# A change to a kernel

A Trainium2 kernel in Tile. Each change is traced through the code before it is run; then its result is given, and at the end why.

## The inputs

The reference program's inputs, by name, type and shape:

~~~text
L0_attn_x: float32 [8, 512, 256]
L0_attn_w_gate: float32 [256, 4]
L0_attn_w_q: float32 [256, 128]
L0_attn_w_k: float32 [4, 256, 128]
L0_attn_w_v: float32 [4, 256, 256]
L0_attn_w_gk1: float32 [4, 256, 16]
L0_attn_w_gk2: float32 [4, 16, 128]
L0_attn_b_gk: float32 [4, 128]
L0_attn_w_ks: float32 [256, 128]
L0_attn_w_vs: float32 [256, 256]
L0_attn_w_gk1s: float32 [256, 16]
L0_attn_w_gk2s: float32 [16, 128]
L0_attn_b_gks: float32 [128]
L0_attn_w_g: float32 [256, 256]
L0_attn_w_o: float32 [256, 256]
L0_attn_norm_w: float32 [64]
L0_ffn_Ws: float32 [256, 8]
L0_ffn_bs: float32 [8]
L0_ffn_W1: float32 [8, 256, 1024]
L0_ffn_b1: float32 [8, 1024]
L0_ffn_W2: float32 [8, 1024, 256]
L0_ffn_b2: float32 [8, 256]
~~~

## The kernel

This version passes the check below. Parts that the changes do not touch are left out, as marked.

~~~python
from contextlib import ExitStack
import concourse.bass as bass
import concourse.tile as tile
from concourse import mybir
from concourse._compat import with_exitstack
F32 = mybir.dt.float32
I32 = mybir.dt.int32
AF = mybir.ActivationFunctionType
ALU = mybir.AluOpType
AX = mybir.AxisListType
P = 128
B, S, D = 8, 512, 256
NC = S // P
NT = B * NC
N = B * S
H, HK, HV = 4, 32, 64
DK, DV = H * HK, H * HV
M = 4
# ... lines 19 to 25 stand in the diff
K = N // E
NJ = K // P
NF = F // P
ROW = D + E
# ... lines 30 to 41 stand in the diff
    ("i16", 16),
    ("i32", 32),
    ("token", NT),
]
_AT, _W = {}, 0
for _name, _n in _WIDTHS:
    _AT[_name] = (_W, _W + _n)
    _W += _n
def _constants():
# ... lines 51 to 65 stand in the diff
        "i16": np.tile(np.arange(16)[None, :], (P, 1)),
# ... lines 67 to 73 stand in the diff
    tc: tile.TileContext,
    x,
    w_gate,
    w_q,
    w_k,
    w_v,
    w_gk1,
    w_gk2,
    b_gk,
    w_ks,
    w_vs,
    w_gk1s,
    w_gk2s,
    b_gks,
    w_g,
    w_o,
    norm_w,
    Ws,
    bs,
    W1,
    b1,
# ... lines 95 to 101 stand in the diff
    PSUM = bass.MemoryType.PSUM
    out_rows = out.rearrange("b s d -> (b s) d")
    cpool = ctx.enter_context(tc.tile_pool(name="cpool", bufs=1))
    dpool = ctx.enter_context(tc.tile_pool(name="dpool", bufs=1, space=bass.MemoryType.DRAM))
    mm = ctx.enter_context(tc.tile_pool(name="mm", bufs=6, space=PSUM))
    acc = ctx.enter_context(tc.tile_pool(name="acc", bufs=2, space=PSUM))
    def bank(name):
# ... lines 109 to 116 stand in the diff
    ident, ones = C("ident"), C("ones")
    mhalf = cpool.tile([P, H * NC], F32, name="mhalf")
    nc.gpsimd.memset(mhalf, -0.5)
    rows = dpool.tile([N, ROW], F32, name="rows")
    rows_v = rows.rearrange("(n p) f -> p n f", p=P)
    prob = cpool.tile([P, E, NT], F32, name="prob")
    nc.scalar.preload_act_table_set("natural_log_exp_and_others")
    def inv_sqrt(pool, sums, scale, n, name):
        v = pool.tile([P, n], F32, tag="isq_v", name=f"isq_v_{name}")
        nc.vector.tensor_scalar(v, sums, scale, EPS, ALU.mult, ALU.add)
        r = pool.tile([P, n], F32, tag="isq_r", name=f"isq_r_{name}")
        nc.gpsimd.tensor_tensor(r, v, mhalf[:, :n], ALU.pow)
        return r
    def layernorm(pool, src, dst, name):
        st = pool.tile([P, NC, 6], F32, tag="ln_st", name=f"ln_st_{name}")
        mv = pool.tile([P, NC, 2], F32, tag="ln_mv", name=f"ln_mv_{name}")
        for c in range(NC):
            nc.vector.bn_stats(st[:, c, :], src[:, c, :])
            nc.vector.bn_aggr(mv[:, c, :], st[:, c, :])
        r = inv_sqrt(pool, mv[:, :, 1], 1.0, NC, f"ln_{name}")
        for c in range(NC):
            nc.vector.tensor_scalar(
                dst[:, c, 0:D], src[:, c, :], mv[:, c, 0:1], r[:, c : c + 1], ALU.subtract, ALU.mult
            )
    def transposed(dst, src, name):
        for k in range(2):
            tp = bank(f"tp_{name}_{k}")
            for c in range(NC):
                nc.tensor.transpose(tp[:, c * P : (c + 1) * P], src[:, c, k * P : (k + 1) * P], ident)
            if k == 0:
                nc.vector.tensor_copy(dst[:, k, :], tp)
            else:
                nc.scalar.copy(dst[:, k, :], tp)
    with ExitStack() as actx:
        wp = actx.enter_context(tc.tile_pool(name="wp", bufs=1))
        bp = actx.enter_context(tc.tile_pool(name="bp", bufs=2))
        sp = actx.enter_context(tc.tile_pool(name="sp", bufs=2))
        up = actx.enter_context(tc.tile_pool(name="up", bufs=2))
        xp = actx.enter_context(tc.tile_pool(name="xp", bufs=3))
        def load_x(b):
            t = xp.tile([P, NC, D], F32, tag="x", name=f"x_{b}")
            nc.sync.dma_start(out=t, in_=x[b].rearrange("(c p) d -> p c d", p=P))
            return t
        xs = {0: load_x(0)}
        wgate = wp.tile([P, 2, M], F32, name="wgate")
        nc.scalar.dma_start(out=wgate, in_=w_gate.rearrange("(k p) m -> p k m", p=P))
        wq = wp.tile([P, 2, DK], F32, name="wq")
        nc.scalar.dma_start(out=wq, in_=w_q.rearrange("(k p) f -> p k f", p=P))
        wgk1 = wp.tile([P, 2, NS, LOW], F32, name="wgk1")
        wgk2 = wp.tile([ONE_ROW + 1, NS, DK], F32, name="wgk2")
        nc.gpsimd.memset(wgk2, 0.0)
        wk = wp.tile([P, 2, NS, DK], F32, name="wk")
        wv = wp.tile([P, 2, NS + 1, DV], F32, name="wv")
        for m in range(NS):
            low, up2, bias = (w_gk1[m], w_gk2[m], b_gk[m : m + 1, :]) if m < M else (w_gk1s, w_gk2s, b_gks.unsqueeze(0))
            nc.scalar.dma_start(out=wgk1[:, :, m, :], in_=low.rearrange("(k p) r -> p k r", p=P))
            nc.scalar.dma_start(out=wgk2[m * LOW : (m + 1) * LOW, m, :], in_=up2)
            nc.scalar.dma_start(out=wgk2[ONE_ROW : ONE_ROW + 1, m, :], in_=bias)
        for m in range(NS):
            nc.sync.dma_start(
                out=wk[:, :, m, :], in_=(w_k[m] if m < M else w_ks).rearrange("(k p) f -> p k f", p=P)
            )
        for m in range(NS + 1):
            src = w_v[m] if m < M else w_vs if m == M else w_g
            nc.sync.dma_start(out=wv[:, :, m, :], in_=src.rearrange("(k p) f -> p k f", p=P))
        wo = wp.tile([P, 2, D], F32, name="wo")
        nc.scalar.dma_start(out=wo, in_=w_o.rearrange("(k p) f -> p k f", p=P))
        nw = wp.tile([P, 1], F32, name="nw")
        for i in range(P // HV):
            nc.scalar.dma_start(out=nw[i * HV : (i + 1) * HV, :], in_=norm_w.unsqueeze(1))
        nc.vector.tensor_scalar(wo, wo, nw, None, ALU.mult)
        wsel = wp.tile([P, 2, E], F32, name="wsel")
# ... lines 189 to 197 stand in the diff
        for t in low_t:
            nc.gpsimd.memset(t[ONE_ROW : ONE_ROW + 1, :], 1.0)
        n_used = 0
        for b in range(B):
# ... lines 202 to 210 stand in the diff
                for k in range(2):
                    nc.tensor.matmul(
                        lp[:, c * M : (c + 1) * M],
                        lhsT=xnT[:, k, c * P : (c + 1) * P],
                        rhs=wgate[:, k, :],
                        start=(k == 0),
                        stop=(k == 1),
                    )
            lg = sp.tile([P, NC, M], F32, tag="lg", name=f"lg_{b}")
            nc.vector.tensor_copy(lg.rearrange("p c m -> p (c m)"), lp[:, : NC * M])
            mx = sp.tile([P, NC], F32, tag="mx", name=f"mx_{b}")
            nc.vector.tensor_reduce(mx, lg, AX.X, ALU.max)
            ex = sp.tile([P, NC, M], F32, tag="ex", name=f"ex_{b}")
            nc.vector.tensor_tensor(ex, lg, mx.unsqueeze(2).to_broadcast([P, NC, M]), ALU.subtract)
            nc.scalar.activation(ex, ex, AF.Exp)
            other = lg.unsqueeze(2).to_broadcast([P, NC, M, M])
            own = lg.unsqueeze(3).to_broadcast([P, NC, M, M])
            ahead = sp.tile([P, NC, M, M], F32, tag="ahead", name=f"ahead_{b}")
            tie = sp.tile([P, NC, M, M], F32, tag="tie", name=f"tie_{b}")
            nc.vector.tensor_tensor(ahead, other, own, ALU.is_gt)
            nc.vector.tensor_tensor(tie, other, own, ALU.is_equal)
            lower = C("lower").unsqueeze(1).to_broadcast([P, NC, M * M])
            nc.vector.tensor_tensor(
                tie.rearrange("p c m j -> p c (m j)"), tie.rearrange("p c m j -> p c (m j)"), lower, ALU.mult
            )
            nc.vector.tensor_tensor(ahead, ahead, tie, ALU.add)
            sel = sp.tile([P, NC, M], F32, tag="sel", name=f"sel_{b}")
            nc.vector.tensor_reduce(sel, ahead, AX.X, ALU.add)
            nc.vector.tensor_scalar(sel, sel, 1.5, None, ALU.is_lt)
            later = sp.tile([P, NC, M], F32, tag="later", name=f"later_{b}")
            nc.vector.memset(later[:, NC - 1, :], 0.0)
            for c in range(NC - 2, -1, -1):
                nc.vector.tensor_tensor(later[:, c, :], later[:, c + 1, :], sel[:, c + 1, :], ALU.add)
            cp = bank(f"cp_{b}")
            nc.tensor.matmul(
                cp[:, : NC * M], lhsT=C("from_t"), rhs=sel.rearrange("p c m -> p (c m)"), start=True, stop=False
            )
            nc.tensor.matmul(cp[:, : NC * M], lhsT=ones, rhs=later.rearrange("p c m -> p (c m)"), start=False, stop=True)
            kept = sp.tile([P, NC, M], F32, tag="kept", name=f"kept_{b}")
            nc.vector.scalar_tensor_tensor(
                kept.rearrange("p c m -> p (c m)"),
                cp[:, : NC * M],
                CAP + 0.5,
                sel.rearrange("p c m -> p (c m)"),
                ALU.is_lt,
                ALU.mult,
            )
            kept16 = sp.tile([P, NC, M], F32, tag="kept16", name=f"kept16_{b}")
            nc.vector.tensor_scalar(kept16, kept, 1.0 / GATE_NORM, None, ALU.mult)
            rw = sp.tile([P, NC, M], F32, tag="rw", name=f"rw_{b}")
            nc.vector.tensor_tensor(rw, ex, sel, ALU.mult)
            tot = sp.tile([P, NC], F32, tag="tot", name=f"tot_{b}")
            nc.vector.tensor_reduce(tot, rw, AX.X, ALU.add)
            nc.vector.reciprocal(tot, tot)
            nc.vector.tensor_tensor(rw, rw, tot.unsqueeze(2).to_broadcast([P, NC, M]), ALU.mult)
            nc.vector.tensor_tensor(rw, rw, kept, ALU.mult)
# ... lines 267 to 285 stand in the diff
                    gp[: NS * LOW, :],
                    lhsT=wgk1[:, k].rearrange("p s r -> p (s r)"),
                    rhs=xnT[:, k, :],
                    start=(k == 0),
                    stop=(k == 1),
                )
            lowt = low_t[b % 2]
            nc.scalar.copy(lowt[: NS * LOW, :], gp[: NS * LOW, :])
            vals = bp.tile([P, NC, NS, DV], F32, tag="vals", name=f"vals_{b}")
            silu = bp.tile([P, NC, DV], F32, tag="silu", name=f"silu_{b}")
            for c in range(NC):
                for i in range(3):
                    vp = bank(f"vp_{b}_{c}_{i}")
                    for k in range(2):
                        nc.tensor.matmul(
                            vp,
                            lhsT=xnT[:, k, c * P : (c + 1) * P],
                            rhs=wv[:, k, 2 * i : 2 * i + 2, :],
                            start=(k == 0),
                            stop=(k == 1),
                        )
                    if i < 2:
                        for j in range(2):
                            m = 2 * i + j
                            nc.scalar.activation(
                                vals[:, c, m, :], vp[:, j * DV : (j + 1) * DV], AF.Copy, scale=kept[:, c, m : m + 1]
                            )
# ... lines 313 to 319 stand in the diff
            op = [acc.tile([P, 2, DV], F32, tag="acc", name=f"op_{b}_{i}") for i in range(NC // 2)]
            for m in range(NS):
                u = f"{b}_{m}"
                zp = bank(f"zp_{u}")
                for c in range(NC):
                    nc.tensor.matmul(
                        zp[:, c * P : (c + 1) * P],
                        lhsT=lowt[:, c * P : (c + 1) * P],
                        rhs=wgk2[:, m, :],
                        start=True,
                        stop=True,
                    )
                lz = up.tile([P, S], F32, tag="lz", name=f"lz_{u}")
                nc.scalar.activation(lz, zp, AF.Abs)
                nc.scalar.activation(lz, lz, AF.Exp, scale=-1.0)
                nc.scalar.activation(lz, lz, AF.Ln, bias=1.0)
                g = up.tile([P, NC, DK], F32, tag="g", name=f"g_{u}")
                gf = g.rearrange("p c f -> p (c f)")
                nc.vector.scalar_tensor_tensor(gf, zp, 0.0, lz, ALU.min, ALU.subtract)
                if m < M:
# ... lines 340 to 371 stand in the diff
                kn = up.tile([P, (NC - 1) * P], F32, tag="kn", name=f"kn_{u}")
                nc.scalar.copy(kn, tp[:, : (NC - 1) * P])
                state = [None]
                for c in range(NC - 1):
                    if c % 2 == 0:
# ... lines 377 to 402 stand in the diff
                        nc.tensor.matmul(
                            o[:, h * HV : (h + 1) * HV],
                            lhsT=a[:, h, :],
                            rhs=vals[:, c, m, h * HV : (h + 1) * HV],
                            start=(m == 0 and c % 2 == 0 and h == 0),
                            stop=(m == NS - 1 and c == 0 and h == H - 1),
                            skip_group_check=True,
                        )
# ... lines 411 to 417 stand in the diff
                            skip_group_check=True,
                        )
            ms = sp.tile([P, NC, H], F32, tag="ms", name=f"ms_{b}")
            for i in range(NC // 2):
                sq = up.tile([P, 2, DV], F32, tag="lz", name=f"sq_{b}_{i}")
                nc.scalar.activation(sq, op[i], AF.Square)
                nc.vector.tensor_reduce(
                    ms[:, 2 * i : 2 * i + 2, :].rearrange("p c h -> p (c h)"),
                    sq.rearrange("p c (h v) -> p (c h) v", h=H),
                    AX.X,
                    ALU.add,
                )
            ri = inv_sqrt(sp, ms.rearrange("p c h -> p (c h)"), 1.0 / HV, NC * H, f"o{b}")
            for i in range(NC // 2):
                og = up.tile([P, 2, DV], F32, tag="g", name=f"og_{b}_{i}")
                nc.vector.tensor_tensor(
                    og.rearrange("p c (h v) -> p (c h) v", h=H),
                    op[i].rearrange("p c (h v) -> p (c h) v", h=H),
                    ri[:, 2 * i * H : 2 * (i + 1) * H].unsqueeze(2).to_broadcast([P, 2 * H, HV]),
                    ALU.mult,
                )
                nc.gpsimd.tensor_tensor(og, og, silu[:, 2 * i : 2 * i + 2, :], ALU.mult)
                tp = bank(f"otp_{b}_{i}")
                for j in range(2):
                    for k in range(2):
                        nc.tensor.transpose(
                            tp[:, (2 * j + k) * P : (2 * j + k + 1) * P], og[:, j, k * P : (k + 1) * P], ident
                        )
                ot = up.tile([P, 4 * P], F32, tag="kt", name=f"ot_{b}_{i}")
                nc.scalar.copy(ot, tp)
                yp = bank(f"yp_{b}_{i}")
                for j in range(2):
                    for k in range(2):
                        nc.tensor.matmul(
                            yp[:, j * D : (j + 1) * D],
                            lhsT=ot[:, (2 * j + k) * P : (2 * j + k + 1) * P],
                            rhs=wo[:, k, :],
                            start=(k == 0),
                            stop=(k == 1),
                        )
# ... lines 458 to 466 stand in the diff
                for k in range(2):
                    nc.tensor.matmul(
                        rp[:, c * E : (c + 1) * E],
                        lhsT=xrT[:, k, c * P : (c + 1) * P],
                        rhs=wsel[:, k, :],
                        start=(k == 0),
                        stop=(k == 1),
                    )
            re = sp.tile([P, NC, E], F32, tag="re", name=f"re_{b}")
            nc.vector.tensor_tensor(
                re,
                rp[:, : NC * E].rearrange("p (c e) -> p c e", c=NC),
                bsel.unsqueeze(1).to_broadcast([P, NC, E]),
                ALU.add,
            )
            rm = sp.tile([P, NC], F32, tag="rm", name=f"rm_{b}")
            nc.vector.tensor_reduce(rm, re, AX.X, ALU.max)
            nc.vector.tensor_tensor(re, re, rm.unsqueeze(2).to_broadcast([P, NC, E]), ALU.subtract)
            nc.scalar.activation(re, re, AF.Exp)
            nc.vector.tensor_reduce(rm, re, AX.X, ALU.add)
            nc.vector.reciprocal(rm, rm)
            nc.vector.tensor_tensor(xr[:, :, D:], re, rm.unsqueeze(2).to_broadcast([P, NC, E]), ALU.mult)
            nc.vector.tensor_copy(prob[:, :, b * NC : (b + 1) * NC].rearrange("p e c -> p c e"), xr[:, :, D:])
            nc.sync.dma_start(out=rows_v[:, b * NC : (b + 1) * NC, :], in_=xr)
    tk = ctx.enter_context(tc.tile_pool(name="tk", bufs=1))
    lw = ctx.enter_context(tc.tile_pool(name="lw", bufs=3))
    fp = ctx.enter_context(tc.tile_pool(name="fp", bufs=2))
    yo = ctx.enter_context(tc.tile_pool(name="yo", bufs=4))
    def load_expert(e):
        w1 = lw.tile([P, 2, F], F32, tag="w1", name=f"w1_{e}")
        nc.sync.dma_start(out=w1, in_=W1[e].rearrange("(k p) f -> p k f", p=P))
        w2 = lw.tile([P, NF, D], F32, tag="w2", name=f"w2_{e}")
        nc.sync.dma_start(out=w2, in_=W2[e].rearrange("(k p) d -> p k d", p=P))
        return w1, w2
    weights = {e: load_expert(e) for e in range(2)}
    b1s = tk.tile([P, E, NF], F32, name="b1s")
    nc.scalar.dma_start(out=b1s, in_=b1.rearrange("e (k p) -> p e k", p=P))
    b2s = tk.tile([P, E, D], F32, name="b2s")
    nc.scalar.dma_start(out=b2s, in_=b2.partition_broadcast(P))
    thr = tk.tile([P, E], I32, name="thr")
    nc.vector.memset(thr, 0)
    for bit in range(29, -1, -1):
        cand = fp.tile([P, E], I32, tag="cand", name=f"cand_{bit}")
        nc.vector.tensor_scalar(cand, thr, 1 << bit, None, ALU.bitwise_or)
        ge = fp.tile([P, E, NT], F32, tag="ge", name=f"ge_{bit}")
        nc.vector.tensor_tensor(ge, prob, cand.bitcast(F32).unsqueeze(2).to_broadcast([P, E, NT]), ALU.is_ge)
        part = fp.tile([P, E], F32, tag="part", name=f"part_{bit}")
        nc.vector.tensor_reduce(part, ge, AX.X, ALU.add)
        cnt = bank(f"cnt_{bit}")
        nc.tensor.matmul(cnt[:, :E], lhsT=ones, rhs=part, start=True, stop=True)
        enough = fp.tile([P, E], I32, tag="enough", name=f"enough_{bit}")
        nc.vector.tensor_scalar(enough, cnt[:, :E], K - 0.5, None, ALU.is_ge)
        nc.vector.copy_predicated(thr, enough, cand)
    thr_b = thr.bitcast(F32).unsqueeze(2).to_broadcast([P, E, NT])
    hit = tk.tile([P, 2, E, NT], F32, name="hit")
    nc.vector.tensor_tensor(hit[:, 0], prob, thr_b, ALU.is_gt)
    nc.vector.tensor_tensor(hit[:, 1], prob, thr_b, ALU.is_equal)
    n_above = tk.tile([P, E], F32, name="n_above")
    nc.vector.tensor_reduce(n_above, hit[:, 0], AX.X, ALU.add)
    ap_ = bank("above")
    nc.tensor.matmul(ap_[:, :E], lhsT=ones, rhs=n_above, start=True, stop=True)
    rest = tk.tile([P, E], F32, name="rest")
    nc.vector.tensor_scalar(rest, ap_[:, :E], -1.0, float(K), ALU.mult, ALU.add)
    pre = tk.tile([P, 2 * E, NT], F32, name="pre0")
    nc.vector.memset(pre[:, :, 0:1], 0.0)
    nc.vector.tensor_copy(pre[:, :, 1:], hit.rearrange("p i e n -> p (i e) n")[:, :, : NT - 1])
    step = 1
    while step < NT:
        nxt = tk.tile([P, 2 * E, NT], F32, name=f"pre{step}")
        nc.vector.tensor_copy(nxt[:, :, :step], pre[:, :, :step])
        nc.vector.tensor_tensor(nxt[:, :, step:], pre[:, :, step:], pre[:, :, : NT - step], ALU.add)
        pre, step = nxt, 2 * step
    bp_ = bank("before")
    nc.tensor.matmul(bp_, lhsT=C("before_t"), rhs=hit.rearrange("p i e n -> p (i e n)"), start=True, stop=False)
    nc.tensor.matmul(bp_, lhsT=ones, rhs=pre.rearrange("p i n -> p (i n)"), start=False, stop=True)
    before = tk.tile([P, 2, E, NT], F32, name="before")
    nc.vector.tensor_copy(before.rearrange("p i e n -> p (i e n)"), bp_)
    rest_b = rest.unsqueeze(2).to_broadcast([P, E, NT])
    taken = tk.tile([P, E, NT], F32, name="taken")
    nc.vector.tensor_tensor(taken, before[:, 1], rest_b, ALU.is_lt)
    nc.vector.tensor_tensor(taken, taken, hit[:, 1], ALU.mult)
    nc.vector.tensor_tensor(taken, taken, hit[:, 0], ALU.add)
    place = tk.tile([P, E, NT], F32, name="place")
    nc.vector.tensor_tensor(place, before[:, 1], rest_b, ALU.min)
    nc.vector.tensor_tensor(place, place, before[:, 0], ALU.add)
    nc.vector.scalar_tensor_tensor(place, place, 1.0, taken, ALU.add, ALU.mult)
    place_i = tk.tile([P, E, NT], I32, name="place_i")
    nc.vector.tensor_scalar(place_i, place, -1.0, None, ALU.add)
    place_a = tk.tile([P, E, NT], I32, name="place_a")
    nc.vector.tensor_scalar(place_a, place_i, 5, None, ALU.arith_shift_right)
    place_b = tk.tile([P, E, NT], I32, name="place_b")
    nc.vector.tensor_scalar(place_b, place_i, 31, None, ALU.bitwise_and)
    who = bank("who")
    for n in range(NT):
        oa = fp.tile([P, E, 16], F32, tag="oa", name=f"oa_{n}")
        nc.vector.tensor_tensor(
            oa,
            place_a[:, :, n : n + 1].to_broadcast([P, E, 16]),
            C("i16").unsqueeze(1).to_broadcast([P, E, 16]),
# ... lines 566 to 568 left out
        nc.vector.tensor_scalar(oa, oa, cst[:, lo : lo + 1], None, ALU.mult)
        ob = fp.tile([P, E, 32], F32, tag="ob", name=f"ob_{n}")
        nc.vector.tensor_tensor(
            ob,
            place_b[:, :, n : n + 1].to_broadcast([P, E, 32]),
            C("i32").unsqueeze(1).to_broadcast([P, E, 32]),
# ... lines 575 to 584 left out
    nc.vector.tensor_tensor(
        own_e,
        who[:, : E * 32].rearrange("p (e b) -> p e b", e=E),
        C("expert").unsqueeze(2).to_broadcast([P, E, 32]),
        ALU.mult,
    )
    sprd = bank("sprd")
    nc.tensor.matmul(
        sprd[:, : E * 32], lhsT=C("spread"), rhs=own_e.rearrange("p e b -> p (e b)"), start=True, stop=True
    )
    pick = tk.tile([P, E, 8, NJ], F32, name="pick")
    for e in range(E):
        nc.vector.tensor_tensor(
            pick[:, e],
            sprd[:, e * 32 : (e + 1) * 32].rearrange("p (q j) -> p q j", q=8),
            C("eighth").unsqueeze(2).to_broadcast([P, 8, NJ]),
            ALU.mult,
        )
    idx_f = tk.tile([P, E, NJ], F32, name="idx_f")
    nc.vector.tensor_reduce(idx_f, pick.rearrange("p e q j -> p e j q"), AX.X, ALU.add)
    idx = tk.tile([P, E * NJ], I32, name="idx")
    nc.vector.tensor_copy(idx, idx_f.rearrange("p e j -> p (e j)"))
    def gather(e):
        xg = fp.tile([P, NJ, ROW], F32, tag="xg", name=f"xg_{e}")
        for j in range(NJ):
            i = e * NJ + j
            nc.gpsimd.indirect_dma_start(
                out=xg[:, j, :],
                out_offset=None,
                in_=rows,
                in_offset=bass.IndirectOffsetOnAxis(ap=idx[:, i : i + 1], axis=0),
            )
        return xg
    xgs = {0: gather(0)}
    for e in range(E):
        if e + 2 < E:
            weights[e + 2] = load_expert(e + 2)
        if e + 1 < E:
            xgs[e + 1] = gather(e + 1)
        w1, w2 = weights.pop(e)
        xg = xgs.pop(e)
        xgT = fp.tile([P, 2, K], F32, tag="xgT", name=f"xgT_{e}")
        transposed(xgT, xg, f"e{e}")
        hT = fp.tile([P, NF, K], F32, tag="hT", name=f"hT_{e}")
        for f in range(NF):
            hp = bank(f"hp_{e}_{f}")
            for k in range(2):
                nc.tensor.matmul(
                    hp, lhsT=w1[:, k, f * P : (f + 1) * P], rhs=xgT[:, k, :], start=(k == 0), stop=(k == 1)
                )
            nc.scalar.activation(hT[:, f, :], hp, AF.Gelu_apprx_tanh, bias=b1s[:, e, f : f + 1])
        for j in range(NJ):
            yp = bank(f"eyp_{e}_{j}")
            for f in range(NF):
                nc.tensor.matmul(
                    yp[:, :D],
                    lhsT=hT[:, f, j * P : (j + 1) * P],
                    rhs=w2[:, f, :],
                    start=(f == 0),
                    stop=(f == NF - 1),
                )
            y = yo.tile([P, D], F32, tag="y", name=f"y_{e}_{j}")
            nc.vector.tensor_tensor(y, yp[:, :D], b2s[:, e, :], ALU.add)
            nc.vector.tensor_scalar(y, y, xg[:, j, D + e : D + e + 1], None, ALU.mult)
            i = e * NJ + j
            nc.gpsimd.indirect_dma_start(
                out=out_rows,
                out_offset=bass.IndirectOffsetOnAxis(ap=idx[:, i : i + 1], axis=0),
                in_=y,
                in_offset=None,
                compute_op=ALU.add,
            )
_INS = [
    "L0_attn_x",
    "L0_attn_w_gate",
    "L0_attn_w_q",
    "L0_attn_w_k",
    "L0_attn_w_v",
    "L0_attn_w_gk1",
    "L0_attn_w_gk2",
    "L0_attn_b_gk",
    "L0_attn_w_ks",
    "L0_attn_w_vs",
    "L0_attn_w_gk1s",
    "L0_attn_w_gk2s",
    "L0_attn_b_gks",
    "L0_attn_w_g",
    "L0_attn_w_o",
    "L0_attn_norm_w",
    "L0_ffn_Ws",
    "L0_ffn_bs",
    "L0_ffn_W1",
    "L0_ffn_b1",
    "L0_ffn_W2",
    "L0_ffn_b2",
]
_OUTS = [((B, S, D), "float32")]
def kernel(**inputs):
    import numpy as _np
    import concourse.bacc as _bacc
# ... lines 685 to 692 stand in the diff
        a = _np.ascontiguousarray(a)
        arrays[f"in_{name}_dram"] = a
        args.append(nc.dram_tensor(f"in_{name}_dram", a.shape, _mybir.dt.from_np(a.dtype), kind="ExternalInput").ap())
    for i, (shape, dtype) in enumerate(_OUTS):
        dt = _mybir.dt.from_np(_np.dtype(dtype))
        args.append(nc.dram_tensor(f"out_{i}_dram", shape, dt, kind="ExternalOutput").ap())
    with _tile.TileContext(nc) as tc:
        kernel_body(tc, *args)
    r = _run(nc, [arrays], core_ids=[0])
    return r.results[0]["out_0_dram"]
~~~

## The check

Each version is built for the chip and then run in the instruction-level simulator with its race detector on. The run must end, and the outputs must be finite and agree with the reference within bounds. A version can fail by a data race, a semaphore race, a deadlock, NaN or inf, wrong values, a read of memory that it has not written, or a refusal by the build. The simulator fills memory that was never written with NaN and refuses most reads of bytes that still belong to an earlier tile. Tile gives a tile its slot at its first write; tiles of one tag take their slots in the order in which the code first writes them, while other ready work may be reordered; a deadlock over slots is found when the kernel is built.

## Change 1, to the kernel above

~~~diff
--- before.py
+++ after.py
@@ -19,7 +19,8 @@
 NS = M + 1
 LOW = 16
 CAP = S // 2
-MID = P // 2 - 1
+BLOCKS = [P >> i for i in range(7)]
+NL = len(BLOCKS)
 GATE_NORM = 16.0
 EPS = 1e-5
 E, F = 8, 1024
@@ -30,12 +31,13 @@
 ONE_ROW = 96
 _WIDTHS = [
     ("ident", P),
-    ("cum", P + 1),
+    ("cum", P),
     ("from_t", P),
     ("before_t", P),
     ("ones", P),
     ("spread", P),
     ("heads", DV),
+    ("head", H),
     ("expert", E),
     ("eighth", 8),
     ("lower", M * M),
@@ -51,15 +53,15 @@
     import numpy as np
     r = np.arange(P)
     s, t = r[:, None], r[None, :]
-    mid = (s <= MID).astype(np.float32)
     c = {
         "ident": s == t,
-        "cum": np.concatenate([(s <= t) - mid, mid], 1),
+        "cum": s <= t,
         "from_t": s >= t,
         "before_t": s < t,
         "ones": np.ones((P, P)),
         "spread": (s % 16) == (t // 8),
         "heads": (s // HK) == (np.arange(DV)[None, :] // HV),
+        "head": (s // HK) == np.arange(H)[None, :],
         "expert": (s // 16) == np.arange(E)[None, :],
         "eighth": (s % 8) == np.arange(8)[None, :],
         "lower": np.tile((np.arange(M)[None, :] < np.arange(M)[:, None]).reshape(1, -1), (P, 1)),
@@ -67,7 +69,12 @@
         "i32": np.tile(np.arange(32)[None, :], (P, 1)),
         "token": np.arange(NT)[None, :] * P + s,
     }
-    return np.concatenate([c[n].astype(np.float32) for n, _ in _WIDTHS], 1), (s <= t).astype(np.int32)
+    pairs = []
+    for size in BLOCKS:
+        q = r[r % size >= size // 2][None, :]
+        pairs.append((s // size == q // size) & (s % size < size // 2))
+    pairs.append(s == t)
+    return np.concatenate([c[n].astype(np.float32) for n, _ in _WIDTHS], 1), np.concatenate(pairs, 1).astype(np.int32)
 @with_exitstack
 def kernel_body(
     ctx: ExitStack,
@@ -95,7 +102,7 @@
     W2,
     b2,
     consts,
-    causal,
+    pairs,
     out,
 ):
     nc = tc.nc
@@ -109,8 +116,8 @@
         return mm.tile([P, 512], F32, tag="mm", name=name)
     cst = cpool.tile([P, _W], F32, name="cst")
     nc.sync.dma_start(out=cst, in_=consts)
-    keep = cpool.tile([P, P], I32, name="keep")
-    nc.scalar.dma_start(out=keep, in_=causal)
+    keep = cpool.tile([P, NL * P // 2 + P], I32, name="keep")
+    nc.scalar.dma_start(out=keep, in_=pairs)
     def C(name):
         lo, hi = _AT[name]
         return cst[:, lo:hi]
@@ -189,9 +196,9 @@
         nc.scalar.dma_start(out=wsel, in_=Ws.rearrange("(k p) e -> p k e", p=P))
         bsel = wp.tile([P, E], F32, name="bsel")
         nc.scalar.dma_start(out=bsel, in_=bs.partition_broadcast(P))
-        n_at, n_q = 4, 2
+        n_at, n_q = 3, 2
         at = [wp.tile([P, H, P], F32, name=f"at{i}") for i in range(n_at)]
-        qbd = [wp.tile([P, NC, H, P], F32, name=f"qbd{i}") for i in range(n_q)]
+        qbd = [wp.tile([P, H, S], F32, name=f"qbd{i}") for i in range(n_q)]
         low_t = [wp.tile([ONE_ROW + 1, S], F32, name=f"low_t{i}") for i in range(2)]
         for t in at + qbd + low_t:
             nc.gpsimd.memset(t, 0.0)
@@ -202,9 +209,9 @@
             if b + 1 < B:
                 xs[b + 1] = load_x(b + 1)
             xt = xs.pop(b)
-            xn = bp.tile([P, NC, D], F32, tag="norm", bufs=3, name=f"xn_{b}")
+            xn = bp.tile([P, NC, D], F32, tag="norm", name=f"xn_{b}")
             layernorm(sp, xt, xn, f"a{b}")
-            xnT = bp.tile([P, 2, S], F32, tag="normT", bufs=3, name=f"xnT_{b}")
+            xnT = bp.tile([P, 2, S], F32, tag="normT", name=f"xnT_{b}")
             transposed(xnT, xn, f"a{b}")
             lp = bank(f"lp_{b}")
             for c in range(NC):
@@ -267,19 +274,8 @@
             qp = bank(f"qp_{b}")
             for k in range(2):
                 nc.tensor.matmul(qp, lhsT=wq[:, k, :], rhs=xnT[:, k, :], start=(k == 0), stop=(k == 1))
-            qs = bp.tile([P, NS, S], F32, tag="qs", name=f"qs_{b}")
-            nc.scalar.activation(qs[:, M, :], qp, AF.Copy, scale=HK**-0.5)
-            for m in range(M):
-                wb = bank(f"wb_{b}_{m}")
-                for c in range(NC):
-                    nc.tensor.matmul(
-                        wb[:, c * P : (c + 1) * P],
-                        lhsT=rw[:, c, m : m + 1].to_broadcast([P, P]),
-                        rhs=ident,
-                        start=True,
-                        stop=True,
-                    )
-                nc.vector.tensor_tensor(qs[:, m, :], wb, qs[:, M, :], ALU.mult)
+            qs = bp.tile([P, S], F32, tag="qs", name=f"qs_{b}")
+            nc.scalar.activation(qs, qp, AF.Copy, scale=HK**-0.5)
             gp = bank(f"gp_{b}")
             for k in range(2):
                 nc.tensor.matmul(
@@ -313,7 +309,8 @@
                     else:
                         nc.scalar.copy(vals[:, c, M, :], vp[:, :DV])
                         sg = up.tile([P, DV], F32, tag="sg", name=f"sg_{b}_{c}")
-                        nc.scalar.activation(sg, vp[:, DV:], AF.Exp, scale=-1.0)
+                        nc.vector.tensor_scalar(sg, vp[:, DV:], -88.0, None, ALU.max)
+                        nc.scalar.activation(sg, sg, AF.Exp, scale=-1.0)
                         nc.gpsimd.tensor_scalar(sg, sg, 1.0, None, ALU.add)
                         nc.vector.reciprocal(sg, sg)
                         nc.vector.tensor_tensor(silu[:, c, :], vp[:, DV:], sg, ALU.mult)
@@ -340,32 +337,64 @@
                     nc.gpsimd.tensor_tensor(g, g, kept16[:, :, m : m + 1].to_broadcast([P, NC, DK]), ALU.mult)
                 else:
                     nc.gpsimd.tensor_scalar(gf, gf, 1.0 / GATE_NORM, None, ALU.mult)
-                up_e = up.tile([P, NC, P + 1], F32, tag="up_e", name=f"up_e_{u}")
-                dn_e = up.tile([P, NC, P], F32, tag="dn_e", name=f"dn_e_{u}")
-                for i in range(NC // 2):
-                    cu = bank(f"cu_{u}_{i}").rearrange("p (c t) -> p c t", c=2)
-                    for j in range(2):
-                        nc.tensor.matmul(
-                            cu[:, j, : P + 1], lhsT=g[:, 2 * i + j, :], rhs=C("cum"), start=True, stop=True
-                        )
-                    nc.scalar.activation(up_e[:, 2 * i : 2 * i + 2, :], cu[:, :, : P + 1], AF.Exp)
-                    nc.scalar.activation(dn_e[:, 2 * i : 2 * i + 2, :], cu[:, :, :P], AF.Exp, scale=-1.0)
-                dec = up.tile([P, NC - 1], F32, tag="dec", name=f"dec_{u}")
-                nc.vector.tensor_tensor(dec, up_e[:, : NC - 1, P - 1], up_e[:, 1:, P], ALU.mult)
+                gc = bank(f"gc_{u}")
+                for c in range(NC):
+                    nc.tensor.matmul(gc[:, c * P : (c + 1) * P], lhsT=g[:, c, :], rhs=C("cum"), start=True, stop=True)
+                HS = S // 2
+                dec = []
+                for i in range(2):
+                    d = up.tile([P, NL + 2, HS], F32, tag="dec", name=f"dec_{u}_{i}")
+                    nc.scalar.copy(d[:, NL, :], gc[:, i * HS : (i + 1) * HS])
+                    for l, size in enumerate(BLOCKS):
+                        cum = d[:, NL, :].rearrange("p (n t) -> p n t", t=size)
+                        rel = d[:, l, :].rearrange("p (n t) -> p n t", t=size)
+                        mid = cum[:, :, size // 2 - 1 : size // 2].to_broadcast([P, HS // size, size // 2])
+                        nc.vector.tensor_tensor(rel[:, :, : size // 2], mid, cum[:, :, : size // 2], ALU.subtract)
+                        nc.vector.tensor_tensor(rel[:, :, size // 2 :], cum[:, :, size // 2 :], mid, ALU.subtract)
+                    cum = d[:, NL, :].rearrange("p (n t) -> p n t", t=P)
+                    nc.vector.tensor_tensor(
+                        d[:, NL + 1, :].rearrange("p (n t) -> p n t", t=P),
+                        cum[:, :, P - 1 : P].to_broadcast([P, HS // P, P]),
+                        cum,
+                        ALU.subtract,
+                    )
+                    nc.scalar.activation(d, d, AF.Exp)
+                    dec.append(d)
                 kp = bank(f"kp_{u}")
                 for k in range(2):
                     nc.tensor.matmul(kp, lhsT=wk[:, k, m, :], rhs=xnT[:, k, :], start=(k == 0), stop=(k == 1))
+                keys = up.tile([P, S], F32, tag="keys", name=f"keys_{u}")
+                nc.scalar.copy(keys, kp)
                 kt = up.tile([P, S], F32, tag="kt", name=f"kt_{u}")
-                nc.vector.tensor_tensor(kt, kp, dn_e.rearrange("p c t -> p (c t)"), ALU.mult)
-                qt = up.tile([P, NC, P], F32, tag="qt", name=f"qt_{u}")
-                nc.gpsimd.tensor_tensor(
-                    qt, qs[:, m, :].rearrange("p (c t) -> p c t", c=NC), up_e[:, :, :P], ALU.mult
-                )
+                for i in range(2):
+                    hs = slice(i * HS, (i + 1) * HS)
+                    nc.vector.tensor_tensor(kt[:, hs], keys[:, hs], dec[i][:, NL + 1, :], ALU.mult)
+                qm = qs
+                if m < M:
+                    wb = bank(f"wb_{u}")
+                    for c in range(NC):
+                        nc.tensor.matmul(
+                            wb[:, c * P : (c + 1) * P],
+                            lhsT=rw[:, c, m : m + 1].to_broadcast([P, P]),
+                            rhs=ident,
+                            start=True,
+                            stop=True,
+                        )
+                    qm = up.tile([P, S], F32, tag="qm", name=f"qm_{u}")
+                    nc.vector.tensor_tensor(qm, wb, qs, ALU.mult)
+                qt = up.tile([P, S], F32, tag="qt", name=f"qt_{u}")
+                for i in range(2):
+                    hs = slice(i * HS, (i + 1) * HS)
+                    nc.gpsimd.tensor_tensor(qt[:, hs], qm[:, hs], dec[i][:, NL, :], ALU.mult)
+                qk = up.tile([P, S], F32, tag="qk", name=f"qk_{u}")
+                nc.gpsimd.tensor_tensor(qk, qm, keys, ALU.mult)
                 qb = qbd[(b * NS + m) % n_q]
                 for h in range(H):
                     hs = slice(h * HK, (h + 1) * HK)
-                    eng = nc.vector if h % 2 == 0 else nc.gpsimd
-                    eng.tensor_copy(qb[hs, :, h, :], qt[hs])
+                    if h % 2 == 0:
+                        nc.vector.tensor_copy(qb[hs, h, :], qm[hs])
+                    else:
+                        nc.scalar.copy(qb[hs, h, :], qm[hs])
                 tp = bank(f"ktp_{u}")
                 for c in range(NC - 1):
                     nc.tensor.transpose(tp[:, c * P : (c + 1) * P], kt[:, c * P : (c + 1) * P], ident)
@@ -377,26 +406,56 @@
                         kv = bank(f"kv_{u}_{c}")
                     add = kv[:, (c % 2) * DV : (c % 2 + 1) * DV]
                     nc.tensor.matmul(add, lhsT=kn[:, c * P : (c + 1) * P], rhs=vals[:, c, m, :], start=True, stop=True)
+                    st = up.tile([P, DV], F32, tag=f"st{c}", name=f"st_{u}_{c}")
+                    nc.vector.tensor_tensor(st, add, C("heads"), ALU.mult)
                     if c > 0:
-                        whole = up.tile([P, DV], F32, tag="whole", name=f"whole_{u}_{c}")
-                        nc.vector.tensor_tensor(whole, add, state[c], ALU.add)
-                        add = whole
-                    st = up.tile([P, DV], F32, tag=f"st{c}", name=f"st_{u}_{c}")
-                    nc.vector.scalar_tensor_tensor(st, add, dec[:, c : c + 1], C("heads"), ALU.mult, ALU.mult)
+                        end = dec[c // 2][:, NL, (c % 2 + 1) * P - 1 : (c % 2 + 1) * P]
+                        nc.vector.scalar_tensor_tensor(st, state[c], end, st, ALU.mult, ALU.add)
                     state.append(st)
                 for c in range(NC):
-                    ap = bank(f"ap_{u}_{c}")
-                    nc.tensor.matmul(
-                        ap,
-                        lhsT=kt[:, c * P : (c + 1) * P],
-                        rhs=qb[:, c].rearrange("p h t -> p (h t)"),
-                        start=True,
-                        stop=True,
-                    )
+                    cs = slice(c * P, (c + 1) * P)
+                    rel = dec[c // 2][:, :NL, (c % 2) * P : (c % 2 + 1) * P]
+                    kd = up.tile([P, NL, P], F32, tag="kd", name=f"kd_{u}_{c}")
+                    nc.gpsimd.tensor_tensor(kd, keys[:, cs].unsqueeze(1).to_broadcast([P, NL, P]), rel, ALU.mult)
+                    qd = up.tile([P, NL, H, P // 2], F32, tag="qd", name=f"qd_{u}_{c}")
+                    for l, size in enumerate(BLOCKS):
+                        n, half = P // size, size // 2
+                        second = rel[:, l, :].rearrange("p (n t) -> p n t", t=size)[:, :, half:]
+                        eng = nc.gpsimd if l % 2 else nc.vector
+                        eng.tensor_tensor(
+                            qd[:, l].rearrange("p h (n t) -> p h n t", t=half),
+                            qb[:, :, cs].rearrange("p h (n t) -> p h n t", t=size)[:, :, :, half:],
+                            second.unsqueeze(1).to_broadcast([P, H, n, half]),
+                            ALU.mult,
+                        )
                     a = at[n_used % n_at]
                     n_used += 1
+                    for l, size in enumerate(BLOCKS):
+                        n, half = P // size, size // 2
+                        if l % 2 == 0:
+                            ap = bank(f"ap_{u}_{c}_{l}")
+                        sc = ap[:, (l % 2) * 256 : (l % 2 + 1) * 256]
+                        nc.tensor.matmul(
+                            sc,
+                            lhsT=kd[:, l, :],
+                            rhs=qd[:, l].rearrange("p h t -> p (h t)"),
+                            start=True,
+                            stop=True,
+                        )
+                        nc.vector.copy_predicated(
+                            a.rearrange("p h (n t) -> p h n t", t=size)[:, :, :, half:],
+                            keep[:, l * P // 2 : (l + 1) * P // 2]
+                            .rearrange("p (n t) -> p n t", t=half)
+                            .unsqueeze(1)
+                            .to_broadcast([P, H, n, half]),
+                            sc.rearrange("p (h n t) -> p h n t", h=H, t=half),
+                        )
+                    sc = ap[:, 256 : 256 + H]
+                    nc.tensor.matmul(sc, lhsT=qk[:, c * P : (c + 1) * P], rhs=C("head"), start=True, stop=True)
                     nc.vector.copy_predicated(
-                        a, keep.unsqueeze(1).to_broadcast([P, H, P]), ap.rearrange("p (h t) -> p h t", h=H)
+                        a,
+                        keep[:, NL * P // 2 :].unsqueeze(1).to_broadcast([P, H, P]),
+                        sc.unsqueeze(2).to_broadcast([P, H, P]),
                     )
                     o = op[c // 2][:, c % 2, :]
                     for h in range(H):
@@ -411,7 +470,7 @@
                     if c > 0:
                         nc.tensor.matmul(
                             o,
-                            lhsT=qt[:, c, :],
+                            lhsT=qt[:, c * P : (c + 1) * P],
                             rhs=state[c],
                             start=False,
                             stop=(m == NS - 1),
@@ -458,9 +517,9 @@
                 xh = xt[:, 2 * i : 2 * i + 2, :].rearrange("p c d -> p (c d)")
                 nc.vector.tensor_tensor(xh, yp, xh, ALU.add)
             nc.sync.dma_start(out=out[b].rearrange("(c p) d -> p c d", p=P), in_=xt)
-            xr = bp.tile([P, NC, ROW], F32, tag="norm", bufs=3, name=f"xr_{b}")
+            xr = bp.tile([P, NC, ROW], F32, tag="norm", name=f"xr_{b}")
             layernorm(sp, xt, xr, f"f{b}")
-            xrT = bp.tile([P, 2, S], F32, tag="normT", bufs=3, name=f"xrT_{b}")
+            xrT = bp.tile([P, 2, S], F32, tag="normT", name=f"xrT_{b}")
             transposed(xrT, xr, f"f{b}")
             rp = bank(f"rp_{b}")
             for c in range(NC):
@@ -685,8 +744,8 @@
     import concourse.tile as _tile
     from concourse import mybir as _mybir
     from concourse.bass_utils import run_bass_kernel_spmd as _run
-    consts, causal = _constants()
-    given = {name: inputs[name] for name in _INS} | {"consts": consts, "causal": causal}
+    consts, pairs = _constants()
+    given = {name: inputs[name] for name in _INS} | {"consts": consts, "pairs": pairs}
     nc = _bacc.Bacc("TRN2", target_bir_lowering=False, num_devices=1)
     arrays, args = {}, []
     for name, a in given.items():
~~~

### Trace

1. Hunks in order.
 - Constants: `MID` goes; `BLOCKS` = 128,64,...,2 and `NL` = 7 arrive. `cum` is 128 wide and `head` (4) is new. `causal` becomes `pairs`, [128, 576].
 - `keep` becomes [P, 576] I32. `n_at` goes from 4 to 3. `qbd` is reshaped to [P, H, S].
 - Tags `norm` and `normT` drop from 3 bufs to 2. `qs` shrinks from [P,5,512] to [P,512].
 - `sg` gets a clamp at -88 before Exp.
 - In pool `up`, `up_e`, `dn_e` and `whole` go, and tag `dec` grows to [P,9,256]. New tags are `keys`, `qm`, `qk`, `kd` and `qd`. PSUM gets `gc`, `wb` per m, and four `ap` banks per chunk.
 - State update, score loop, diagonal, `qt` slices, and renamed inputs.

2. Mask contents. For size 128, `q` holds 64..127 and the mask is s < 64. For size 2, `q` holds the odd t and the mask is s = t-1. Each list is 64 wide; 7*64 = 448, plus `s == t` of 128, gives 576, which matches `NL * P // 2 + P`. Any pair s < t splits at exactly one size, so all s <= t are covered. The `at` tiles start from `nc.gpsimd.memset(t, 0.0)`, so s > t stays zero and every other position is rewritten each chunk. Going to three tiles only adds waits.

3. Decay. `cum` holds running sums of gates that are <= 0. The first half stores mid - cum[s] and the second cum[t] - mid, both <= 0, so Exp stays at or below 1. Their product is exp(cum[t]-cum[s]), as needed. Row 7 holds cum and row 8 holds cum[127]-cum. Rows 0..6 are written in both halves, row 7 by `nc.scalar.copy`, row 8 by the subtract, all before `nc.scalar.activation(d, d, AF.Exp)`. At size 2 each half is 1 wide and `mid` is [P,128,1], still legal.

4. State. At c = 0, `st` is add*heads. At c = 1, `end` is `dec[0][:, 7, 255:256]`; at c = 2, it is `dec[1][:, 7, 127:128]`. Both are exp of the chunk's total, and `kt` already carries exp(total - cum). The scale [P,1] is in SBUF, and `state[c]` is the entry state of chunk c. The recurrence is right.

5. Score banks. l = 0,2,4,6 call `bank`; odd l uses columns 256:512. At l = 6 the scores use 0:256 and the diagonal uses 256:260 of the same bank. Does a second `start=True` in one bank harm the first group? Each group is one finished matmul, so clearing written-bits loses nothing: the Trainium skill's page on PSUM says that only bits are cleared, not data. The diagonal gives sc[s,h], the sum over features of qk in head h, and `s == t` picks it.

6. Engines. GpSimd reads `keys`, `rel`, `qb`, `qm`, `dec` and `qs`, all SBUF. `kp`, `wb` and `gc` are read by Vector or Scalar only, and `wb` is the only PSUM operand in its multiply. `qb` copies start on partitions 0,32,64,96 and write the diagonal head blocks that the memset left zero elsewhere. In the clamp, exp(88) is about 1.65e38, finite.

7. Slots of `dec`. Two tiles per m with bufs=2: `dec_{m}_0` and `_1` fill both slots, and the next m's first write waits for this m's last readers (`kd`, `qd`, `qt`, `kt`, `end`). None of those needs the next m's tiles, so there is no cycle. `mm` has six banks, each consumed soon after filling.

8. Space in the attention phase, bytes per partition. Do the growths fit?
 - `cpool`: `_W` = 6*128 + 256 + 4 + 8 + 8 + 16 + 16 + 32 + 32 = 1140, so 4560 (4576 padded); `keep` 2304; `mhalf` 64; `prob` 1024. About 7968.
 - `wp`: wgate 32, wq 1024, wgk1 640, wgk2 2560, wk 5120, wv 12288, wo 2048, nw 32, wsel 64, bsel 32 = 23840. `at` 3*2048 = 6144, `qbd` 2*8192 = 16384, `low_t` 2*2048 = 4096. Total 50464.
 - `bp`, two bufs: norm 4224, normT 4096, qs 2048, vals 20480, silu 4096 = 34944, so 69888.
 - `sp`: about 1504 per set, so 3008.
 - `xp`: 3*4096 = 12288.
 - `up`: lz, g, keys, kt, qm, qt, qk at 2048 = 14336; dec 9*256*4 = 9216; kn 1536; st0..st2 3072; kd 3584; qd 7168; sg 1024. Sum 39936, times 2 = 79872.
 Total 7968+50464+69888+3008+12288+79872 = 223488.

9. The limit. The Trainium skill's page on SBUF gives 224 KiB active less 16 KiB of descriptor scratch, about 208 KiB = 212992. The total is 10496 over, twice the 5 KiB margin. The same sum for the passing version: cpool 6176; wp 52512; bp 12672+12288+20480+40960+8192 = 94592; sp 3008; xp 12288; up 18992*2 = 37984. That is 206560, which fits. The savings (24704 in `bp`, 2048 in `at`) do not pay for +41888 in `up` and about +1800 in `cpool`.

10. Does anything release space first? `wp`, `bp`, `sp`, `up` and `xp` are all entered on `actx` and stay open together through the batch loop. `tk`, `lw`, `fp` and `yo` open later and are not counted. Tags `lz`, `g` and `kt` are already shared with `sq`, `og` and `ot`. The sum stands, unless the builder reserves no scratch: 223488 is below 229376. The GpSimd queue issues indirect DMAs here, whose descriptor rings need that scratch.

11. Weighing. The arithmetic, masks, slot order and PSUM use close. The only fault found is space: about 218.2 KiB asked of 208 KiB, certain on every schedule and met at build time, before any simulation. The residual doubt is the exact reserved size. The forecast is a build refusal for lack of SBUF.

Verdict before the run: the build refuses it (chance of passing: 24 in 100).

### Result

The version was refused by the build.

~~~text
ValueError: Not enough space for pool "xp" with 12 kb per partition, max_allocated=0 in MemoryType.SB. There was 1.59375 kb per partition left
  Pool allocated at kernel.py:162
  line 759, in kernel: kernel_body(tc, *args)
~~~

## Trying a fix

Steps 8 and 9 found this shortage. "xp" asks for 12 kb where 1.59375 kb remains, so 10.40625 kb is missing, close to step 9's 10496 bytes. Dropping one `qbd` tile frees 8 kb and one `kd` slot frees 3.5 kb, while every algorithmic line stays.

~~~diff
--- before.py
+++ after.py
@@ -197,5 +197,5 @@
         bsel = wp.tile([P, E], F32, name="bsel")
         nc.scalar.dma_start(out=bsel, in_=bs.partition_broadcast(P))
-        n_at, n_q = 3, 2
+        n_at, n_q = 3, 1
         at = [wp.tile([P, H, P], F32, name=f"at{i}") for i in range(n_at)]
         qbd = [wp.tile([P, H, S], F32, name=f"qbd{i}") for i in range(n_q)]
@@ -416,5 +416,5 @@
                     cs = slice(c * P, (c + 1) * P)
                     rel = dec[c // 2][:, :NL, (c % 2) * P : (c % 2 + 1) * P]
-                    kd = up.tile([P, NL, P], F32, tag="kd", name=f"kd_{u}_{c}")
+                    kd = up.tile([P, NL, P], F32, tag="kd", bufs=1, name=f"kd_{u}_{c}")
                     nc.gpsimd.tensor_tensor(kd, keys[:, cs].unsqueeze(1).to_broadcast([P, NL, P]), rel, ALU.mult)
                     qd = up.tile([P, NL, H, P // 2], F32, tag="qd", name=f"qd_{u}_{c}")
~~~

The 11.5 kb freed makes 13.09375 kb available for the 12 kb of "xp", leaving 1.09375 kb. The single `qbd` tile is rewritten only after the previous `qd` reads, and each `kd` waits for matmuls of the preceding chunk, which need no later tile, so no slot cycle appears. Later pools open after these close. What remains is a fault in the new score arithmetic or its access patterns that the refusal hid. Chance of passing: 80 in 100.

The patched version passed the check.

The run confirms that the freed space suffices and that the score arithmetic, which the refusal had hidden, agrees within the check's bounds; the patched version was not run on a chip. The patch cures the overflow, giving up the overlap that a second `qbd` and a second `kd` slot allow. Neither hunk alone frees 10656 bytes. `bufs=1` on `qd` in place of the `qbd` cut would leave 96 bytes by count, untried.

## Why change 1 failed

Pools open at the same time must fit together: that rule comes from the message, and the 208 KiB scale from the Trainium skill's page on SBUF. Before the change the same pools summed to 206592, which left 6240 spare. The change adds a net 16896, so that spare could not absorb it. The patched sum is 211712, with 1120 bytes free.

On a chip. The build refuses this version, so no program exists and nothing reaches a chip.

The trace in hindsight. The forecast was right. Steps 8 to 10 decided it; step 8's total of 223488 recounts exactly and agrees with the message.

Step 9 is false in "212992": taken with step 8's total, the message implies 212832, so its "10496 over" is 10656. Its "twice the 5 KiB margin" is false as well: its own sums leave the passing version 212992 - 206560 = 6432, the true spare is 6240, and 10656 is about 1.7 times that. Its "18992*2 = 37984" leaves `up_e` at 2064 unpadded; padded to 2080 it gives 19008*2 = 38016, so "206560" is 206592 and "+41888 in `up`" is +41856.

Step 10's doubt whether the builder reserves no scratch is settled: `xp` was refused at a limit of about 207.8 KiB, not 224. The refused build could not test steps 2 to 7 on masks, decay, state, banks and slots; the patched version ran those lines, with one `qbd` and one `kd` slot, and passed.

To carry over. When a change adds or enlarges SBUF tiles or raises a `bufs`, add up, per partition, every SBUF pool open at the same time, with each tag's largest tile padded to 32 bytes and multiplied by its bufs. Compare the total with the roughly 208 KiB that the builder offers, even where other tags shrink in the same change.
